# A change to a kernel

A Trainium2 kernel in raw Bass. Each change is traced through the code before it is run; then its result is given, and at the end why.

## The inputs

The reference program's inputs, by name, type and shape:

~~~text
L0_attn_x: float32 [2, 512, 256]
L0_attn_qkv_w: float32 [3072, 256]
L0_attn_qkv_b: float32 [3072]
L0_attn_out_w: float32 [256, 2048]
L0_attn_out_b: float32 [256]
L0_attn_sinks: float32 [32]
L0_ffn_ln1_w: float32 [256]
L0_ffn_wq: float32 [256, 2048]
L0_ffn_wk: float32 [256, 512]
L0_ffn_wv: float32 [256, 512]
L0_ffn_wo: float32 [2048, 256]
L0_ffn_ln2_w: float32 [256]
L0_ffn_gate_w: float32 [256, 8]
L0_ffn_w1: float32 [8, 256, 1024]
L0_ffn_w2: float32 [8, 1024, 256]
L0_ffn_w3: float32 [8, 256, 1024]
L0_c: float32 [2, 256]
L0_wmod: float32 [256, 1536]
~~~

## The kernel

This version passes the check below. Parts that the changes do not touch are left out, as marked.

~~~python
from contextlib import ExitStack
import concourse.bass as bass
from concourse import mybir
F32 = mybir.dt.float32
F32R = mybir.dt.float32r
U32 = mybir.dt.uint32
I32 = mybir.dt.int32
ALU = mybir.AluOpType
ACT = mybir.ActivationFunctionType
P = 128
BATCH, SEQ, D = 2, 512, 256
NT = BATCH * SEQ // P
TB = SEQ // P
KC = D // P
HD = 64
HALF = HD // 2
NKV, QM = 8, 4
HQ = QM * HD
# ... lines 19 to 26 left out
MAXT = ((MAXP + 1) * TP + XT * P + P - 1) // P - 2
# ... lines 28 to 33 left out
SEGU = NKV * TB
NU = 4 * SEGU
QUAD = 4 * TB
NQUAD = NU // QUAD
NG = NU // TB
def windowed(u):
    return u < 2 * SEGU
def keys(u):
    return min(u % TB + 1, 2) if windowed(u) else u % TB + 1
def first_key(u):
    return u % TB - keys(u) + 1
KT = [0]
for _u in range(NU):
# ... lines 47 to 52 stand in the diff
        return ("k", quad + 1, m - 6) if quad + 1 < NQUAD else None
    for first, part in ((0, 2), (3, 3), (9, 4), (12, 5)):
        if m in (first, first + 1):
# ... lines 56 to 68 stand in the diff
    yield from (("q", 1, i) for i in range(2))
def by_scalar(item):
    kind, index, _ = item
# ... lines 72 to 76 left out
ITEM, HIGH, PAIR, OUT = {}, {}, {}, []
def count_items():
    every = list(prologue_items())
# ... lines 80 to 86 stand in the diff
        high += by_scalar(item)
        HIGH[item] = high
        if item[0] in "qk" and item[2] == 1:
# ... lines 90 to 101 stand in the diff
    kd = nc.dram_tensor("kd", (2, P, 4, SEQ), F32, kind="Internal").ap()
    ctx = ExitStack()
    with ctx:
# ... lines 105 to 109 left out
        def sem(name):
            return ctx.enter_context(nc.semaphore(name))
        N_CONST = 12
        idn = sb("idn", [P, P])
        sink_b = sb("sink_b", [P, NKV * QM])
# ... lines 115 to 121 left out
        hb = sb("hb", [P, TB, D])
        hTh = sb("hTh", [P, KC, NT * P], F32R)
        hTl = sb("hTl", [P, KC, NT * P], F32R)
# ... lines 125 to 146 left out
        nmax = sb_att("nmax", [P, 4, QM])
        sums = sb_att("sums", [P, 4, QM])
        esin = sb_att("esin", [P, 4, QM])
# ... lines 150 to 152 left out
        wqraw = sb_att("wqraw", [P, KC, HQ])
        wkvraw = sb_att("wkvraw", [P, KC, 4 * HD])
        woraw = sb_att("woraw", [P, 2 * D])
        wqh = sb_att("wqh", [P, 2, KC, HQ], F32R)
        wql = sb_att("wql", [P, 2, KC, HQ], F32R)
        wkvh = sb_att("wkvh", [P, 2, KC, 4 * HD], F32R)
        wkvl = sb_att("wkvl", [P, 2, KC, 4 * HD], F32R)
        woh = sb_att("woh", [P, 2, 2 * D], F32R)
# ... lines 161 to 163 left out
        st = sb_att("st", [P, 2, 2, SEQ], F32R)
        tmp = sb_att("tmp", [P, 4, SEQ])
# ... lines 166 to 169 left out
        rdenx = sb_att("rdenx", [P, QM * HD])
        rS = sb_att("rS", [P, 2, 2 * P])
# ... lines 172 to 240 left out
        psO = bank("psO")
        psP = bank("psP")
# ... lines 243 to 248 left out
        ld_wq = sem("ld_wq")
        ld_wkv = sem("ld_wkv")
        ld_wo = sem("ld_wo")
        ld_q = sem("ld_q")
        ld_kt = sem("ld_kt")
        st_out = sem("st_out_of_stage")
# ... lines 255 to 270 left out
        v_h = sem("v_h")
        v_htl = sem("v_htl")
        v_pj = sem("v_pj")
        v_k0 = sem("v_k0")
        v_max = sem("v_max")
# ... lines 276 to 292 left out
        a_pj = sem("a_pj")
        a_exp = sem("a_exp")
        a_es = sem("a_es")
# ... lines 296 to 298 left out
        g_seq = sem("g_seq")
# ... lines 300 to 314 stand in the diff
        s_mod = sem("s_mod")
        s_trig = sem("s_trig")
        s_pj = sem("s_pj")
# ... lines 318 to 320 left out
        s_Y = sem("s_Y")
        s_rx = sem("s_rx")
        a_rx = sem("a_rx")
# ... lines 324 to 344 left out
        def wait(eng, signal, value):
            if value > 0:
                eng.wait_ge(signal, value)
        def apart(eng):
            eng.nop(nofuse=True)
# ... lines 350 to 358 left out
        def _(sp):
            def load_wq(g):
                wait(sp, g_wq, g)
                w = (w_attn if g < NG // 2 else w_ffn)[g % NKV].rearrange("p (k c) -> p k c", k=KC)
                for k in range(KC):
                    for r in range(2):
                        dst = wqraw[:, k, r * P:(r + 1) * P]
                        if g < NG // 2:
                            src = w[:, k, 0:HQ].rearrange("p (h r d) -> p h r d", h=QM, r=2)[:, :, r, :]
                            dst = dst.rearrange("p (h d) -> p h d", h=QM)
                        else:
                            src = w[:, k, r * P:(r + 1) * P]
                        sp.dma_start(dst, src).then_inc(ld_wq, 16)
# ... lines 372 to 383 left out
            def load_wo(g):
                wait(sp, g_wo, g)
                sp.dma_start(woraw[:, :], (wo_attn if g < NG // 2 else wo_ffn)[g % NKV]).then_inc(ld_wo, 16)
            def store_q(g):
                if g < NG // 2:
                    sp.wait_ge(g_pl, 2 * TURN["q", g])
                else:
                    sp.wait_ge(v_pj, ITEM["q", g, 1])
                wait(sp, ld_q, 64 * (g - 1))
                sp.dma_start(qd[g % 2], st[:, :, :, :].bitcast(F32).rearrange("p c r n -> p (c r) n")).then_inc(st_out, 16)
# ... lines 394 to 465 left out
            load_wq(1)
            store_q(0)
# ... lines 468 to 503 stand in the diff
            sp.wait_ge(v_slot, 1)
# ... lines 505 to 511 left out
        def _(pool):
            G = nc.gpsimd
            GA, GB = modb[:, :, 2 * D:3 * D], modb[:, :, 5 * D:6 * D]
# ... lines 515 to 520 left out
            def gate_rows(m, piece):
                if piece == 0:
                    link(G.tensor_scalar(gsign, m, 0.0, 2.0, ALU.is_ge, ALU.mult))
                elif piece == 1:
                    link(G.tensor_scalar(gsign, gsign, 1.0, None, ALU.subtract))
                elif piece == 2:
                    link(G.tensor_tensor(m, m, gsign, ALU.mult))
                elif piece == 3:
# ... lines 529 to 585 stand in the diff
                G.tensor_tensor(ol[:, u % 2, :], oS[:, u % 2, :], oh[:, u % 2, :], ALU.subtract).then_inc(g_ol, 1)
            def spread(u):
                pool.wait_ge(v_rden, u + 1)
                wait(pool, s_rx, u)
                apart(pool)
                G.tensor_copy(rdenx[:, :].rearrange("p (h d) -> p h d", h=QM),
                              rden[:, u % 4, :].unsqueeze(2).broadcast_to([P, QM, HD])).then_inc(g_rx, 1)
            def residual(t):
                pool.wait_ge(v_ye, t + 1)
                apart(pool)
# ... lines 596 to 655 stand in the diff
            for t in range(NT):
# ... lines 657 to 670 left out
        def _(pe):
            mm = nc.tensor.matmul
            turn = nc.tensor.transpose
# ... lines 674 to 682 left out
            def turn_trig():
                pe.wait_ge(ld_k, 16 * (N_CONST + 16))
                for i in range(2):
                    pe.wait_ge(a_trig, i + 1)
# ... lines 687 to 701 stand in the diff
                    for w, a in ((wqh, hTh), (wqh, hTl), (wql, hTh)):
# ... lines 703 to 713 stand in the diff
                    for w, a in ((wkvh, hTh), (wkvh, hTl), (wkvl, hTh)):
# ... lines 715 to 725 stand in the diff
                if bias and quad == 0 and t == 0:
# ... lines 727 to 733 left out
                if bias:
# ... lines 735 to 755 stand in the diff
                g = u // TB
                if j == 0 and u % TB == 0:
                    pe.wait_ge(ld_q, 64 * (g + 1))
                    pe.wait_ge(ld_kt, 64 * min(g + 1, NG // 2) + 32 * max(g + 1 - NG // 2, 0))
# ... lines 760 to 766 left out
            def turn_probs(u, k):
                kt = KT[u] + k + 1
                if k == 0:
                    pe.wait_ge(a_exp, QM * (u + 1))
                wait(pe, v_pl, kt - 2)
                for j in range(QM):
                    last = turn(psX[kt % 2][:, j * P:(j + 1) * P], probs(u, j)[:, k * P:(k + 1) * P], idn[:, :])
# ... lines 774 to 783 stand in the diff
                if k == 0:
                    wait(pe, v_os, u)
                    if u % QUAD < TB:
                        pe.wait_ge(v_pj, ITEM["v", u // QUAD, u % TB])
# ... lines 788 to 799 left out
            def out_project(u):
# ... lines 801 to 808 left out
                for i in range(2):
                    for a, w in ((oh, woh), (ol, woh), (oh, wol)):
                        last = mm(psY[t // 2][:, t % 2 * D:(t % 2 + 1) * D], a[:, u % 2, i * P:(i + 1) * P],
                                  w[:, g % 2, i * D:(i + 1) * D], start=(first and n == 0),
                                  stop=(g % NKV == NKV - 1 and n == 5), skip_group_check=True)
# ... lines 814 to 884 stand in the diff
                project_k(0, i)
            for t in range(TB):
                project_v(0, t)
            for n in range(2, 3 * BATCH):
# ... lines 889 to 895 stand in the diff
                    step_causal(u)
            def logits(t):
                n = 0
                for k in range(KC):
                    for a in (hTh, hTl):
                        n += 1
                        last = mm(psS[0][:, t * 2 * NE:(t + 1) * 2 * NE], a[:, k, t * P:(t + 1) * P], gw[:, k, :],
# ... lines 903 to 909 stand in the diff
            for t in range(TB, NT):
                pe.wait_ge(v_h, 4 * TB + t + 1)
                wait(pe, v_pl, KT[NU])
# ... lines 913 to 991 left out
        def _(act):
            copy = lambda o, i: nc.scalar.activation(o, i, ACT.Copy)
# ... lines 994 to 997 left out
            def high(item):
# ... lines 999 to 1006 stand in the diff
                    if index == 0 and part == 0:
# ... lines 1008 to 1014 left out
            def exp_head(u, j):
                act.wait_ge(v_max, QM * u + j + 1)
                if j == 0:
                    wait(act, v_rden, u - 3)
                pj = probs(u, j)
# ... lines 1020 to 1026 stand in the diff
                kt = KT[u] + k + 1
                act.wait_ge(s_X, kt)
                wait(act, s_PV, kt - 2)
                copy(pTh[:, kt % 2, :], psX[kt % 2][:, :]).then_inc(a_ph, 1)
            def scale_of(u):
                act.wait_ge(s_rx, u + 1)
                wait(act, v_os, u - 1)
                copy(rS[:, u % 2, :], psP[:, 0:2 * P]).then_inc(a_rx, 1)
            def out_hi(u):
                act.wait_ge(v_os, u + 1)
                wait(act, s_Y, u - 1)
                copy(oh[:, u % 2, :], oS[:, u % 2, :]).then_inc(a_oh, 1)
            squared = [0]
# ... lines 1040 to 1053 left out
            def between(u):
# ... lines 1055 to 1072 left out
                    if r == 9:
                        root(5, b)
# ... lines 1075 to 1132 stand in the diff
            for j in range(4):
                for r in range(2):
# ... lines 1135 to 1138 left out
            act.wait_ge(ld_k, 16 * (N_CONST + 16))
            for i, src in ((0, costok), (1, sintok)):
# ... lines 1141 to 1148 stand in the diff
            act.wait_ge(v_seq, 1)
            copy(biasv[0:33, :], biasraw).then_inc(a_bias, 1)
            act.wait_ge(g_zero, 1)
            act.wait_ge(v_k0, 2)
# ... lines 1153 to 1160 stand in the diff
                else:
                    step_causal(u)
# ... lines 1163 to 1220 left out
        def _(dve):
# ... lines 1222 to 1231 left out
            SA, CA, GA, SB, CB, GB = (modb[:, :, i * D:(i + 1) * D] for i in range(6))
# ... lines 1233 to 1249 left out
            def rope(pair, part):
                kind, index = pair
# ... lines 1252 to 1264 left out
                ins.then_inc(v_pj, 1)
            def low(item):
# ... lines 1267 to 1275 stand in the diff
                    V.tensor_tensor(lo, psP[:, 0:4 * HD].rearrange("p (g d) -> p g d", g=4), hi, ALU.subtract).then_inc(v_pj, 1)
                else:
                    V.tensor_tensor(st[:, 1, part, :], psP[:, :], st[:, 0, part, :], ALU.subtract).then_inc(v_pj, 1)
            def take(item):
                if by_scalar(item):
                    low(item)
                else:
                    rope(item[:2], item[2])
            def mask_max(u, j):
                h = QM * u + j
                n = keys(u) * P
                dve.wait_ge(s_S, h + 1)
                if j == 0 and u >= TB:
                    dve.wait_ge(s_X, KT[u - TB + 1])
# ... lines 1290 to 1295 stand in the diff
                if windowed(u):
                    dve.wait_ge(a_es, u + 1)
                    V.tensor_tensor(den[:, u % 4, :], sums[:, u % 4, :], esink[:, u % 4, :], ALU.add).then_inc(v_den, 1)
                    dve.wait_ge(v_den, u + 1)
                    d = den
                V.reciprocal(rden[:, u % 4, :], d[:, u % 4, :]).then_inc(v_rden, 1)
            def probs_lo(u, k):
                kt = KT[u] + k + 1
                dve.wait_ge(a_ph, kt)
                V.tensor_tensor(pTl[:, kt % 2, :], psX[kt % 2][:, :], pTh[:, kt % 2, :], ALU.subtract).then_inc(v_pl, 1)
            def scale_out(u):
                dve.wait_ge(s_PV, KT[u + 1])
                wait(dve, g_ol, u - 1)
                dve.wait_ge(a_rx, u + 1)
                V.tensor_tensor(oS[:, u % 2, :], psO[:, 0:2 * P], rS[:, u % 2, :], ALU.mult).then_inc(v_os, 1)
            def take_y(n):
# ... lines 1312 to 1314 left out
                src = psY[t // 2][:, t % 2 * D:(t % 2 + 1) * D]
# ... lines 1316 to 1358 left out
            def expert_features(t):
# ... lines 1360 to 1414 stand in the diff
            for row in (0, 32):
# ... lines 1416 to 1430 left out
            link(V.tensor_scalar(CA, CA, 1.0, None, ALU.add))
# ... lines 1432 to 1440 stand in the diff
            rope(("q", 0), 1)
# ... lines 1442 to 1593 left out
    low = half * math.log(icl / (beta * 2 * math.pi)) / math.log(theta)
    high = half * math.log(icl / (alpha * 2 * math.pi)) / math.log(theta)
# ... lines 1596 to 1606 left out
    before = np.where(j <= i, NEG, 0.0)
# ... lines 1608 to 1612 left out
def kernel(L0_attn_x, L0_attn_qkv_w, L0_attn_qkv_b, L0_attn_out_w, L0_attn_out_b, L0_attn_sinks,
# ... lines 1614 to 1625 left out
    nq, nk = NKV * HQ, NKV * HD
# ... lines 1627 to 1652 left out
    for name, a in ins.items():
        arrays[f"in_{name}"] = np.ascontiguousarray(a)
        args.append(nc.dram_tensor(f"in_{name}", a.shape, mybir.dt.from_np(a.dtype), kind="ExternalInput").ap())
    for name in ("xg", "yg"):
        args.append(nc.dram_tensor(name, ((MAXT + 2) * P, D), F32, kind="Internal").ap())
# ... lines 1658 to 1661 left out
~~~

## The check

Each version is built for the chip and then run in the instruction-level simulator with its race detector on. The run must end, and the outputs must be finite and agree with the reference within bounds. A version can fail by a data race, a semaphore race, a deadlock, NaN or inf, wrong values, a read of memory that it has not written, or a refusal by the build. The simulator fills memory that was never written with NaN and refuses most reads of bytes that still belong to an earlier tile. The race detector takes semaphore waits and drains, with what follows from them, as order. Queue order serves between TensorE's matmuls and transposes, except in the row-tile case below; on another engine it does not order a compute instruction's write after an earlier compute instruction's read, whatever the distance. It also counts as data races, when nothing orders them, two engines on one PSUM bank and 32-partition quadrant, reads included; two matmuls from different row tiles of one tiling mode into one bank and quadrant; and two Pool instructions in which different Q7 cores both read or both write the same 16 partitions, the cores being counted from each operand's start partition. A wait on an engine's compute instruction covers its earlier compute instructions. Most reads of SBUF or PSUM bytes last written under another tensor's name are refused, padding included.

## Change 1, to the kernel above

~~~diff
--- before.py
+++ after.py
@@ -47,6 +47,8 @@
     KT.append(KT[-1] + keys(_u))
 def ahead(u):
     quad, m = divmod(u, QUAD)
+    if u % SEGU in (15, 18):
+        return ("f", 2 * (u // SEGU + 1) + (u % SEGU == 18), 0)
     if m in (5, 8, 11, 14):
         return ("v", quad + 1, m // 3 - 1) if quad + 1 < NQUAD else None
     if m in (6, 7):
@@ -56,13 +58,8 @@
             g = 4 * quad + part
             return ("q", g, m - first) if g < NG else None
     return None
-def turned(u):
-    seg, r = divmod(u, SEGU)
-    if r not in (14, 15):
-        return ()
-    return tuple(TB * (seg + 1) + 2 * (r - 14) + i for i in range(2))
 def prologue_items():
-    yield from (("f", t, 0) for t in range(TB))
+    yield from (("f", n, 0) for n in range(2))
     yield from (("q", 0, i) for i in range(2))
     yield from (("k", 0, i) for i in range(2))
     yield from (("v", 0, t) for t in range(TB))
@@ -80,7 +77,6 @@
     for u in range(NU):
         if ahead(u):
             every.append(ahead(u))
-        every += [("f", n, 0) for n in turned(u)]
     high = 0
     for p, item in enumerate(every):
         ITEM[item] = p + 1
@@ -90,12 +86,10 @@
             PAIR[item[:2]] = len(PAIR)
             OUT.append((OUT[-1] if OUT else 0) + (0 if item[:2] == ("k", 0) else 16))
 count_items()
-BANKED = []
-for _u in range(NU):
-    _n = BANKED[-1] if BANKED else sum(1 for _ in prologue_items())
-    BANKED.append(_n + (1 if ahead(_u) else 0) + len(turned(_u)))
 WPAIRS = [k for k in PAIR if not by_scalar((k[0], k[1], 0)) and k != ("k", 0)]
 TURN = {k: n + 1 for n, k in enumerate(WPAIRS)}
+def turns(u):
+    return 0 <= u < NU and ahead(u) is not None and ahead(u)[2] == 1 and ahead(u)[:2] in TURN
 def build(nc, x, w_attn, wo_attn, b_attn, outb, sinks, w_ffn, wo_ffn, ln1, ln2, gate, w_moe,
           cT, wmod, rope_cos, rope_sin, mask_win, mask_causal, ident, expert_ids, before, xg, yg, out):
     qd = nc.dram_tensor("qd", (2, P, 4, SEQ), F32, kind="Internal").ap()
@@ -300,15 +294,15 @@
         g_zero = sem("g_zero")
         g_pad = sem("g_pad")
         g_x = sem("g_x")
-        g_wqh = sem("g_wqh")
+        a_wqh = sem("a_wqh")
         g_wq = sem("g_wq")
-        g_wkvh = sem("g_wkvh")
+        a_wkvh = sem("a_wkvh")
         g_wkv = sem("g_wkv")
-        g_woh = sem("g_woh")
+        a_woh = sem("a_woh")
         g_wo = sem("g_wo")
-        g_es = sem("g_es")
+        v_es = sem("v_es")
         g_pa = sem("g_pa")
-        g_ph = sem("g_ph")
+        a_rh = sem("a_rh")
         g_pl = sem("g_pl")
         g_ol = sem("g_ol")
         g_rx = sem("g_rx")
@@ -468,36 +462,100 @@
             place_q(0)
             store_k(0)
             place_k(0)
-            load_wo(1)
             load_wq(2)
             load_wkv(1, 0)
             store_q(1)
             place_q(1)
             load_wq(3)
-            def step(u):
+            load_wkv(1, 1)
+            def place(g):
+                place_k(g)
+                place_q(g)
+            def step_window(u):
                 quad, m = divmod(u, QUAD)
-                g = u // TB
-                for at, part in ((3, 2), (5, 3), (12, 4), (15, 5)):
-                    if m == at and 4 * quad + part < NG:
-                        store_q(4 * quad + part)
-                if m % TB == 0 and g + 1 < NG:
-                    place_k(g + 1)
-                    if g >= 1:
+                g = 4 * quad
+                if m == 0:
+                    if quad:
+                        store_q(g + 1)
+                        place_k(g + 1)
                         place_q(g + 1)
-                if m == 1 and quad + 1 < NQUAD:
-                    load_wkv(quad + 1, 1)
-                for at, part in ((2, 4), (5, 5), (11, 6), (14, 7)):
-                    if m == at and 4 * quad + part < NG:
-                        load_wq(4 * quad + part)
-                if m == 3 and quad + 2 < NQUAD:
+                    else:
+                        place_k(1)
+                if m == 2:
+                    load_wq(g + 4)
+                if m == 3:
+                    load_wo(g + 1)
+                if m == 4:
                     load_wkv(quad + 2, 0)
-                if m == 9 and quad + 1 < NQUAD:
+                    store_q(g + 2)
+                    place(g + 2)
+                if m == 6:
+                    load_wq(g + 5)
+                if m == 7:
+                    load_wo(g + 2)
+                    store_q(g + 3)
+                if m == 8:
+                    place(g + 3)
+                if m == 10:
                     store_k(quad + 1)
-                for at, part in ((1, 1), (5, 2), (11, 3), (14, 4)):
-                    if m == at and 1 < 4 * quad + part < NG:
-                        load_wo(4 * quad + part)
+                    load_wq(g + 6)
+                if m == 11:
+                    load_wo(g + 3)
+                if m == 12:
+                    place_k(g + 4)
+                    load_wkv(quad + 2, 1)
+                if m == 13:
+                    store_q(g + 4)
+                    place_q(g + 4)
+                if m == 14:
+                    load_wq(g + 7)
+                if m == 15:
+                    load_wo(g + 4)
+            def step_causal(u):
+                quad, m = divmod(u, QUAD)
+                g = 4 * quad
+                more = quad + 1 < NQUAD
+                if m == 0:
+                    place(g + 1)
+                if m == 2:
+                    store_q(g + 2)
+                    if more:
+                        load_wq(g + 4)
+                    load_wo(g + 1)
+                if m == 4:
+                    place(g + 2)
+                    if quad + 2 < NQUAD:
+                        load_wkv(quad + 2, 0)
+                if m == 5:
+                    store_q(g + 3)
+                    if more:
+                        load_wq(g + 5)
+                if m == 7:
+                    load_wo(g + 2)
+                if m == 8:
+                    if more:
+                        store_k(quad + 1)
+                    place(g + 3)
+                if m == 10 and more:
+                    load_wq(g + 6)
+                if m == 11:
+                    if more:
+                        store_q(g + 4)
+                    load_wo(g + 3)
+                if m == 12:
+                    if more:
+                        place(g + 4)
+                    if quad + 2 < NQUAD:
+                        load_wkv(quad + 2, 1)
+                if m == 14 and more:
+                    store_q(g + 5)
+                    load_wq(g + 7)
+                    load_wo(g + 4)
             for u in range(NU):
-                step(u)
+                if u < 2 * SEGU - QUAD // 2:
+                    step_window(u)
+                else:
+                    step_causal(u)
             sp.wait_ge(s_ht, TB)
             sp.dma_start(before_s[:, :], before).then_inc(ld_before, 16)
             load_expert(0, range(NPC))
@@ -529,57 +587,41 @@
                     link(G.tensor_scalar(m, m, 0.25, None, ALU.max))
                 else:
                     link(G.tensor_tensor(m, m, gsign, ALU.mult))
-            def split_wq(g):
-                pool.wait_ge(ld_wq, 64 * (g + 1))
-                if g >= 2:
-                    pool.wait_ge(s_pj, ITEM["q", g - 2, 1])
-                apart(pool)
-                G.tensor_copy(wqh[:, g % 2, :, :], wqraw[:, :, :]).then_inc(g_wqh, 1)
-                pool.wait_ge(g_wqh, g + 1)
+            def low_wq(g):
+                pool.wait_ge(a_wqh, g + 1)
                 apart(pool)
                 G.tensor_tensor(wql[:, g % 2, :, :], wqraw[:, :, :], wqh[:, g % 2, :, :], ALU.subtract).then_inc(g_wq, 1)
-            def split_wkv(quad, which):
-                pool.wait_ge(ld_wkv, 64 * (2 * quad + which + 1))
-                if quad:
-                    pool.wait_ge(s_pj, ITEM["v", quad - 1, TB - 1] if which else ITEM["k", quad - 1, 1])
-                apart(pool)
-                G.tensor_copy(wkvh[:, which, :, :], wkvraw[:, :, :]).then_inc(g_wkvh, 1)
-                pool.wait_ge(g_wkvh, 2 * quad + which + 1)
+            def low_wkv(quad, which):
+                pool.wait_ge(a_wkvh, 2 * quad + which + 1)
                 apart(pool)
                 G.tensor_tensor(wkvl[:, which, :, :], wkvraw[:, :, :], wkvh[:, which, :, :], ALU.subtract).then_inc(g_wkv, 1)
-            def split_wo(g):
-                pool.wait_ge(ld_wo, 16 * (g + 1))
-                if g >= 2:
-                    pool.wait_ge(s_Y, TB * (g - 1))
-                apart(pool)
-                G.tensor_copy(woh[:, g % 2, :], woraw[:, :]).then_inc(g_woh, 1)
-                pool.wait_ge(g_woh, g + 1)
+            def low_wo(g):
+                pool.wait_ge(a_woh, g + 1)
                 apart(pool)
                 G.tensor_tensor(wol[:, g % 2, :], woraw[:, :], woh[:, g % 2, :], ALU.subtract).then_inc(g_wo, 1)
-            def rope_high(pair):
-                n = TURN[pair]
+            def low_weights(u):
+                quad, m = divmod(u, QUAD)
+                for at, part in ((0, 3), (4, 4), (8, 5), (12, 6)):
+                    if m == at and 4 * quad + part < NG:
+                        low_wq(4 * quad + part)
+                for at, part in ((1, 0), (5, 1), (9, 2), (13, 3)):
+                    if m == at and 4 * quad + part > 0:
+                        low_wo(4 * quad + part)
+                if m == 2 and quad + 1 < NQUAD:
+                    low_wkv(quad + 1, 1)
+                if m == 10 and quad + 2 < NQUAD:
+                    low_wkv(quad + 2, 0)
+            def rope_sum(pair):
                 pool.wait_ge(v_pj, ITEM[pair + (1,)])
                 apart(pool)
                 G.tensor_tensor(tmp[:, 0, :], tmp[:, 0, :], tmp[:, 1, :], ALU.subtract).then_inc(g_pa, 1)
                 G.tensor_tensor(tmp[:, 2, :], tmp[:, 2, :], tmp[:, 3, :], ALU.add).then_inc(g_pa, 1)
-                if PAIR[pair] > 0:
-                    pool.wait_ge(st_out, OUT[PAIR[pair] - 1])
-                pool.wait_ge(g_pa, 2 * n)
-                apart(pool)
-                G.tensor_copy(st[:, 0, 0, :], tmp[:, 0, :]).then_inc(g_ph, 1)
-                G.tensor_copy(st[:, 0, 1, :], tmp[:, 2, :]).then_inc(g_ph, 1)
             def rope_low(pair):
                 n = TURN[pair]
-                pool.wait_ge(g_ph, 2 * n)
-                apart(pool)
-                G.tensor_tensor(st[:, 1, 0, :], tmp[:, 0, :], st[:, 0, 0, :], ALU.subtract).then_inc(g_pl, 1)
-                G.tensor_tensor(st[:, 1, 1, :], tmp[:, 2, :], st[:, 0, 1, :], ALU.subtract).then_inc(g_pl, 1)
-            def sink_in(u):
-                pool.wait_ge(v_max, QM * (u + 1))
-                wait(pool, a_es, u - 3)
-                apart(pool)
-                g = u // TB % NKV
-                G.tensor_tensor(esin[:, u % 4, :], sink_b[:, g * QM:(g + 1) * QM], nmax[:, u % 4, :], ALU.add).then_inc(g_es, 1)
+                for r in range(2):
+                    pool.wait_ge(a_rh, 2 * n - 1 + r)
+                    apart(pool)
+                    G.tensor_tensor(st[:, 1, r, :], tmp[:, 2 * r, :], st[:, 0, r, :], ALU.subtract).then_inc(g_pl, 1)
             def out_low(u):
                 pool.wait_ge(a_oh, u + 1)
                 apart(pool)
@@ -596,60 +638,37 @@
                 link(G.tensor_tensor(yN[:, t, :], yN[:, t, :], GA[:, t // TB, :], ALU.mult))
                 G.tensor_tensor(xN[:, t, :], xN[:, t, :], yN[:, t, :], ALU.add).then_inc(g_x, 1)
             def step(u):
-                quad, m = divmod(u, QUAD)
                 seg, r = divmod(u, SEGU)
-                if 0 <= u - 1 < 2 * SEGU:
-                    sink_in(u - 1)
                 if 0 <= u - 4 < NU:
                     out_low(u - 4)
-                if 0 <= u - 2 < NU:
-                    spread(u - 2)
+                if seg in (1, 2) and 3 <= r < 3 + TB:
+                    residual(TB * (seg - 1) + r - 3)
+                if turns(u - 1):
+                    rope_low(ahead(u - 1)[:2])
                 if u < NU:
-                    for at, pair in ((2, ("q", 4 * quad + 2)), (5, ("q", 4 * quad + 3)), (8, ("k", quad + 1)),
-                                     (11, ("q", 4 * quad + 4)), (14, ("q", 4 * quad + 5))):
-                        if pair in TURN and m == at:
-                            rope_high(pair)
-                        if pair in TURN and m == at + 1:
-                            rope_low(pair)
-                    if m == 0:
-                        split_wo(4 * quad) if quad else None
-                        if quad + 1 < NQUAD:
-                            split_wkv(quad + 1, 0)
-                    if m == 1:
-                        split_wq(4 * quad + 3)
-                    if m == 3 and quad + 1 < NQUAD:
-                        split_wkv(quad + 1, 1)
-                    if m == 4:
-                        split_wo(4 * quad + 1)
-                        if quad + 1 < NQUAD:
-                            split_wq(4 * quad + 4)
-                    if m == 10:
-                        split_wo(4 * quad + 2)
-                        if quad + 1 < NQUAD:
-                            split_wq(4 * quad + 5)
-                    if m == 13:
-                        split_wo(4 * quad + 3)
-                        if quad + 1 < NQUAD:
-                            split_wq(4 * quad + 6)
-                    if seg in (1, 2) and 3 <= r < 3 + TB:
-                        residual(TB * (seg - 1) + r - 3)
-                    if seg in (0, 2) and 20 <= r < 25:
-                        gate_rows(GA if seg == 0 else GB, r - 20)
+                    low_weights(u)
+                if turns(u):
+                    rope_sum(ahead(u)[:2])
+                if 0 <= u - 1 < NU:
+                    spread(u - 1)
+                if seg in (0, 2) and 20 <= r < 25:
+                    gate_rows(GA if seg == 0 else GB, r - 20)
             G.memset(sq[:, :], 0.0).then_inc(g_zero, 1)
-            split_wq(0)
-            split_wkv(0, 0)
-            split_wkv(0, 1)
+            low_wq(0)
+            low_wkv(0, 0)
+            low_wkv(0, 1)
             pads = vpad[:, :, :, :, 0:8 * HD].rearrange("p a c t (g x) -> p (a c t) g x", x=2 * HD)[:, :, :, 0:HD]
             G.memset(pads.bitcast(F32), 0.0)
             G.memset(vpad[:, :, :, :, 8 * HD:9 * HD].rearrange("p a c t x -> p (a c t) x").bitcast(F32), 0.0).then_inc(g_pad, 1)
-            rope_high(("q", 0))
+            rope_sum(("q", 0))
             rope_low(("q", 0))
-            split_wq(1)
-            split_wo(0)
-            rope_high(("q", 1))
+            low_wq(1)
+            low_wo(0)
+            rope_sum(("q", 1))
             rope_low(("q", 1))
-            split_wq(2)
-            for u in range(NU + 4):
+            low_wkv(1, 0)
+            low_wq(2)
+            for u in range(NU + 5):
                 step(u)
             pool.wait_ge(v_slot, 1)
             pool.wait_ge(st_zero, 16 * 15)
@@ -687,15 +706,13 @@
                     for t in range(TB):
                         last = turn(psX[i][:, t * P:(t + 1) * P], tmp[:, 2 + i, t * P:(t + 1) * P], idn[:, :])
                     last.then_inc(s_trig, 1)
-            def begin_item(item, u=None):
+            def begin_item(item):
                 wait(pe, v_pj, ITEM[item] - 1)
-                if u is not None and u >= 2:
-                    pe.wait_ge(a_rx, min(u - 1, NU))
-            def project_q(g, i, u=None):
-                begin_item(("q", g, i), u)
+            def project_q(g, i):
+                begin_item(("q", g, i))
                 seg = g // NKV
                 pe.wait_ge(g_wq, g + 1)
-                pe.wait_ge(v_pj, ITEM["f", TB * (seg + 1) - 1, 0])
+                pe.wait_ge(v_pj, ITEM["f", 2 * seg + 1, 0])
                 b = seg % BATCH
                 n = 0
                 for k in range(KC):
@@ -703,11 +720,11 @@
                         n += 1
                         last = mm(psP[:, :], w[:, g % 2, k, i * P:(i + 1) * P], a[:, k, b * SEQ:(b + 1) * SEQ], start=(n == 1), stop=(n == 3 * KC))
                 last.then_inc(s_pj, 1)
-            def project_k(quad, i, u=None):
-                begin_item(("k", quad, i), u)
+            def project_k(quad, i):
+                begin_item(("k", quad, i))
                 seg = quad // 2
                 pe.wait_ge(g_wkv, 2 * quad + 1)
-                pe.wait_ge(v_pj, ITEM["f", TB * (seg + 1) - 1, 0])
+                pe.wait_ge(v_pj, ITEM["f", 2 * seg + 1, 0])
                 b = seg % BATCH
                 n = 0
                 for k in range(KC):
@@ -715,11 +732,11 @@
                         n += 1
                         last = mm(psP[:, :], w[:, 0, k, i * P:(i + 1) * P], a[:, k, b * SEQ:(b + 1) * SEQ], start=(n == 1), stop=(n == 3 * KC))
                 last.then_inc(s_pj, 1)
-            def project_v(quad, t, u=None):
-                begin_item(("v", quad, t), u)
+            def project_v(quad, t):
+                begin_item(("v", quad, t))
                 seg = quad // 2
                 pe.wait_ge(g_wkv, 2 * quad + 2)
-                pe.wait_ge(v_pj, ITEM["f", TB * (seg + 1) - 1, 0])
+                pe.wait_ge(v_pj, ITEM["f", 2 * seg + 1, 0])
                 at = (seg % BATCH * TB + t) * P
                 n = 0
                 bias = seg < 2
@@ -735,21 +752,24 @@
                     c = quad % 2 * 4 * HD
                     last = mm(psP[:, 0:4 * HD], pick[:, :], biasv[:, c:c + 4 * HD], start=False, stop=True)
                 last.then_inc(s_pj, 1)
-            def turn_features(n, u=None):
-                begin_item(("f", n, 0), u)
-                pe.wait_ge(v_h, n + 1)
-                src = hb[:, n % TB, :]
+            def turn_features(n):
+                begin_item(("f", n, 0))
+                pe.wait_ge(v_h, 2 * n + 2)
                 for k in range(KC):
-                    last = turn(psP[:, k * P:(k + 1) * P], src[:, k * P:(k + 1) * P], idn[:, :])
+                    for i in range(2):
+                        last = turn(psP[:, (2 * k + i) * P:(2 * k + i + 1) * P],
+                                    hb[:, (2 * n + i) % TB, k * P:(k + 1) * P], idn[:, :])
                 last.then_inc(s_pj, 1)
-            def project(item, u):
+            def project(item):
                 kind, index, part = item
                 if kind == "q":
-                    project_q(index, part, u)
+                    project_q(index, part)
                 elif kind == "k":
-                    project_k(index, part, u)
+                    project_k(index, part)
+                elif kind == "v":
+                    project_v(index, part)
                 else:
-                    project_v(index, part, u)
+                    turn_features(index)
             def scores(u, j):
                 h = QM * u + j
                 wait(pe, v_max, h - 1)
@@ -774,10 +794,8 @@
                 last.then_inc(s_X, 1)
             def turn_scale(u):
                 pe.wait_ge(g_rx, u + 1)
-                pe.wait_ge(v_pj, BANKED[min(u + 1, NU - 1)])
-                wait(pe, a_rx, u)
                 for i in range(2):
-                    last = turn(psP[:, i * P:(i + 1) * P], rdenx[:, i * P:(i + 1) * P], idn[:, :])
+                    last = turn(psO[:, (2 + i) * P:(3 + i) * P], rdenx[:, i * P:(i + 1) * P], idn[:, :])
                 last.then_inc(s_rx, 1)
             def values(u, k):
                 kt = KT[u] + k + 1
@@ -814,71 +832,65 @@
                         n += 1
                 last.then_inc(s_Y, 1)
             def step_window(u):
-                item = ahead(u) if u < NU else None
-                old = 0 <= u - 2 < NU
-                nk = keys(u - 2) if old else 0
+                nk = keys(u - 2) if u >= 2 else 0
+                scores(u, 0)
                 if nk > 0:
                     turn_probs(u - 2, 0)
-                if 0 <= u - 3 < NU:
-                    values(u - 3, keys(u - 3) - 1)
-                scores(u, 0)
-                scores(u, 1)
-                if old:
-                    turn_scale(u - 2)
+                if u >= 3 and keys(u - 3) > 1:
+                    values(u - 3, 0)
                 if nk > 1:
                     turn_probs(u - 2, 1)
-                if item:
-                    project(item, u)
-                if 0 <= u - 4 < NU:
-                    out_project(u - 4)
+                if u >= 3:
+                    values(u - 3, keys(u - 3) - 1)
+                scores(u, 1)
+                if u >= 3:
+                    turn_scale(u - 3)
                 scores(u, 2)
+                if u >= 5:
+                    out_project(u - 5)
                 scores(u, 3)
-                if nk > 1:
-                    values(u - 2, 0)
-                for n in turned(u):
-                    turn_features(n, u)
+                if ahead(u):
+                    project(ahead(u))
             def step_causal(u):
                 now = u < NU
-                item = ahead(u) if now else None
                 nk = keys(u - 2) if u - 2 < NU else 0
                 if now:
                     scores(u, 0)
                 if nk > 0:
                     turn_probs(u - 2, 0)
-                    turn_scale(u - 2)
                 if now:
                     scores(u, 1)
+                if u == 2 * SEGU:
+                    values(u - 3, 0)
+                if u - 3 < NU:
+                    values(u - 3, keys(u - 3) - 1)
+                if now:
+                    scores(u, 2)
+                if u - 3 < NU:
+                    turn_scale(u - 3)
                 if nk > 1:
                     turn_probs(u - 2, 1)
-                if u - 3 < NU:
-                    values(u - 3, keys(u - 3) - 1)
-                if item:
-                    project(item, u)
-                if u - 4 < NU:
-                    out_project(u - 4)
+                if now:
+                    scores(u, 3)
+                if now and ahead(u):
+                    project(ahead(u))
                 if nk > 2:
                     turn_probs(u - 2, 2)
-                if now:
-                    scores(u, 2)
                 if nk > 1:
                     values(u - 2, 0)
+                if nk > 2:
+                    values(u - 2, 1)
                 if nk > 3:
                     turn_probs(u - 2, 3)
-                if nk > 2:
-                    values(u - 2, 1)
-                if now:
-                    scores(u, 3)
+                out_project(u - 5)
                 if nk > 3:
                     values(u - 2, 2)
-                if now:
-                    for n in turned(u):
-                        turn_features(n, u)
             pe.wait_ge(v_cb, KC * BATCH)
             modulation(0)
             modulation(1)
             turn_trig()
-            for t in range(TB):
-                turn_features(t)
+            for n in range(2):
+                turn_features(n)
             for i in range(2):
                 project_q(0, i)
             for i in range(2):
@@ -889,7 +901,7 @@
                 modulation(n)
             for i in range(2):
                 project_q(1, i)
-            for u in range(NU + 4):
+            for u in range(NU + 5):
                 if u < 2 * SEGU:
                     step_window(u)
                 else:
@@ -903,7 +915,7 @@
                                   start=(t == 0 and n == 1), stop=(n == 2 * KC), skip_group_check=True)
                 last.then_inc(s_rt, 1)
             pe.wait_ge(v_gate, 1)
-            pe.wait_ge(v_pj, ITEM["f", 5 * TB - 1, 0])
+            pe.wait_ge(v_pj, ITEM["f", 9, 0])
             pe.wait_ge(v_max, QM * NU)
             for t in range(TB):
                 logits(t)
@@ -999,8 +1011,8 @@
                 kind, index, part = item
                 act.wait_ge(s_pj, ITEM[item])
                 if kind == "f":
-                    t = index % NT
-                    copy(hTh[:, :, t * P:(t + 1) * P], psP[:, 0:D].rearrange("p (k n) -> p k n", k=KC)).then_inc(a_pj, 1)
+                    at = index % TB * 2 * P
+                    copy(hTh[:, :, at:at + 2 * P], psP[:, :].rearrange("p (k n) -> p k n", k=KC)).then_inc(a_pj, 1)
                 elif kind == "v":
                     if index >= 2:
                         act.wait_ge(s_PV, KT[QUAD * (index - 1)])
@@ -1020,7 +1032,7 @@
                 nc.scalar.activation(pj, pj, ACT.Exp, bias=nmax[:, u % 4, j:j + 1], scale=-1.0,
                                      accum_out=sums[:, u % 4, j:j + 1]).then_inc(a_exp, 1)
             def sink_exp(u):
-                act.wait_ge(g_es, u + 1)
+                act.wait_ge(v_es, u + 1)
                 wait(act, v_den, u - 3)
                 nc.scalar.activation(esink[:, u % 4, :], esin[:, u % 4, :], ACT.Exp).then_inc(a_es, 1)
             def probs_hi(u, k):
@@ -1075,58 +1087,93 @@
                 if seg == 4 and r in (2, 4):
                     for i in range(2):
                         square(TB + r - 2 + i, (v_ye, 3 * TB + r - 1 + i))
+            def high_wq(g):
+                act.wait_ge(ld_wq, 64 * (g + 1))
+                if g >= 2:
+                    act.wait_ge(s_pj, ITEM["q", g - 2, 1])
+                copy(wqh[:, g % 2, :, :], wqraw[:, :, :]).then_inc(a_wqh, 1)
+            def high_wkv(quad, which):
+                act.wait_ge(ld_wkv, 64 * (2 * quad + which + 1))
+                if quad:
+                    act.wait_ge(s_pj, ITEM["v", quad - 1, TB - 1] if which else ITEM["k", quad - 1, 1])
+                copy(wkvh[:, which, :, :], wkvraw[:, :, :]).then_inc(a_wkvh, 1)
+            def high_wo(g):
+                act.wait_ge(ld_wo, 16 * (g + 1))
+                if g >= 2:
+                    act.wait_ge(s_Y, TB * (g - 1))
+                copy(woh[:, g % 2, :], woraw[:, :]).then_inc(a_woh, 1)
+            def high_weights(u):
+                quad, m = divmod(u, QUAD)
+                for at, part in ((0, 3), (4, 4), (8, 5), (12, 6)):
+                    if m == at and 4 * quad + part < NG:
+                        high_wq(4 * quad + part)
+                for at, part in ((1, 0), (5, 1), (9, 2), (13, 3)):
+                    if m == at and 4 * quad + part > 0:
+                        high_wo(4 * quad + part)
+                if m == 2 and quad + 1 < NQUAD:
+                    high_wkv(quad + 1, 1)
+                if m == 10 and quad + 2 < NQUAD:
+                    high_wkv(quad + 2, 0)
+            def rope_high(pair):
+                n = TURN[pair]
+                if PAIR[pair] > 0:
+                    act.wait_ge(st_out, OUT[PAIR[pair] - 1])
+                for r in range(2):
+                    act.wait_ge(g_pa, 2 * n - 1 + r)
+                    copy(st[:, 0, r, :], tmp[:, 2 * r, :]).then_inc(a_rh, 1)
             def step_window(u):
                 item = ahead(u)
                 nk = keys(u - 2) if u >= 2 else 0
-                if u >= 1:
-                    sink_exp(u - 1)
+                high_weights(u)
                 if nk > 0:
                     probs_hi(u - 2, 0)
                 exp_head(u, 0)
                 if u >= 3:
-                    out_hi(u - 3)
-                if nk > 0:
-                    scale_of(u - 2)
+                    scale_of(u - 3)
                 if nk > 1:
                     probs_hi(u - 2, 1)
+                if u >= 4:
+                    out_hi(u - 4)
                 exp_head(u, 1)
+                exp_head(u, 2)
                 if item and by_scalar(item):
                     high(item)
-                exp_head(u, 2)
+                if u >= 1:
+                    sink_exp(u - 1)
+                if turns(u - 1):
+                    rope_high(ahead(u - 1)[:2])
                 exp_head(u, 3)
                 between(u)
-                for n in turned(u):
-                    high(("f", n, 0))
             def step_causal(u):
                 now = u < NU
-                item = ahead(u) if now else None
                 nk = keys(u - 2) if u - 2 < NU else 0
+                if now:
+                    high_weights(u)
+                if nk > 0:
+                    probs_hi(u - 2, 0)
+                if now:
+                    exp_head(u, 0)
+                if u - 3 < NU:
+                    scale_of(u - 3)
+                if now:
+                    exp_head(u, 1)
                 if u == 2 * SEGU:
                     sink_exp(u - 1)
-                if now:
-                    exp_head(u, 0)
-                if nk > 0:
-                    probs_hi(u - 2, 0)
-                    scale_of(u - 2)
                 if nk > 1:
                     probs_hi(u - 2, 1)
                 if now:
-                    exp_head(u, 1)
-                if u - 3 < NU:
-                    out_hi(u - 3)
-                if item:
-                    high(item)
+                    exp_head(u, 2)
                 if nk > 2:
                     probs_hi(u - 2, 2)
+                if now and ahead(u):
+                    high(ahead(u))
                 if nk > 3:
                     probs_hi(u - 2, 3)
                 if now:
-                    exp_head(u, 2)
                     exp_head(u, 3)
+                if u - 4 < NU:
+                    out_hi(u - 4)
                 between(u)
-                if now:
-                    for n in turned(u):
-                        high(("f", n, 0))
             act.wait_ge(ld_c, 32)
             nc.scalar.activation(cE[:, :], cS[:, :], ACT.Exp, scale=-1.0).then_inc(a_ec, 1)
             b_q = b_attn.rearrange("(g c) -> c g", c=QKV)
@@ -1141,8 +1188,11 @@
                 copy(tmp[:, 2 + i, :].rearrange("p (t j d) -> p t j d", t=TB, j=4),
                      src[:, :, HALF:HD].unsqueeze(2).broadcast_to([P, TB, 4, HALF])).then_inc(a_trig, 1)
             root(0, None)
-            for t in range(TB):
-                high(("f", t, 0))
+            high_wq(0)
+            high_wkv(0, 0)
+            for n in range(2):
+                high(("f", n, 0))
+            high_wkv(0, 1)
             for i, dst in ((0, cosT), (1, sinT)):
                 act.wait_ge(s_trig, i + 1)
                 copy(dst[:, :], psX[i][:, :]).then_inc(a_trig, 1)
@@ -1153,8 +1203,14 @@
             for r in range(2):
                 act.wait_ge(v_k0, 2 + r)
                 copy(st0[:, 0, r, :], tmp0[:, 2 * r, :]).then_inc(a_k0, 1)
+            rope_high(("q", 0))
             for t in range(TB):
                 high(("v", 0, t))
+            high_wq(1)
+            high_wo(0)
+            rope_high(("q", 1))
+            high_wkv(1, 0)
+            high_wq(2)
             for u in range(NU + 5):
                 if u < 2 * SEGU:
                     step_window(u)
@@ -1267,9 +1323,9 @@
                 kind, index, part = item
                 dve.wait_ge(a_pj, HIGH[item])
                 if kind == "f":
-                    t = index % NT
-                    V.tensor_tensor(hTl[:, :, t * P:(t + 1) * P], psP[:, 0:D].rearrange("p (k n) -> p k n", k=KC),
-                                    hTh[:, :, t * P:(t + 1) * P], ALU.subtract).then_inc(v_pj, 1)
+                    at = index % TB * 2 * P
+                    V.tensor_tensor(hTl[:, :, at:at + 2 * P], psP[:, :].rearrange("p (k n) -> p k n", k=KC),
+                                    hTh[:, :, at:at + 2 * P], ALU.subtract).then_inc(v_pj, 1)
                 elif kind == "v":
                     lo, hi = (vpad[:, index % 2, c, part, HD:9 * HD].rearrange("p (g x) -> p g x", x=2 * HD)[:, :, 0:HD]
                               for c in (1, 0))
@@ -1290,6 +1346,11 @@
                 apart(dve)
                 V.tensor_tensor_reduce(probs(u, j), psS[j % 2][:, 0:n], mcau[:, SEQ - n:], -SCALE, 3e38,
                                        ALU.add, ALU.min, nmax[:, u % 4, j:j + 1]).then_inc(v_max, 1)
+            def sink_in(u):
+                dve.wait_ge(v_max, QM * (u + 1))
+                wait(dve, a_es, u - 3)
+                g = u // TB % NKV
+                V.tensor_tensor(esin[:, u % 4, :], sink_b[:, g * QM:(g + 1) * QM], nmax[:, u % 4, :], ALU.add).then_inc(v_es, 1)
             def denominator(u):
                 dve.wait_ge(a_exp, QM * (u + 1))
                 d = sums
@@ -1360,55 +1421,51 @@
                 V.scalar_tensor_tensor(rows_of(t), yN[:, t, :], rs[:, t:t + 1], ln2_b[:, :],
                                        ALU.mult, ALU.mult).then_inc(v_h, 1)
             def step_window(u):
-                item = ahead(u)
                 nk = keys(u - 2) if u >= 2 else 0
-                if u >= 1:
-                    denominator(u - 1)
+                if u >= 1 and ahead(u - 1):
+                    take(ahead(u - 1))
                 mask_max(u, 0)
+                if u >= 2:
+                    denominator(u - 2)
                 mask_max(u, 1)
+                mask_max(u, 2)
                 if nk > 0:
                     probs_lo(u - 2, 0)
+                if u >= 1:
+                    sink_in(u - 1)
                 if u >= 3:
                     scale_out(u - 3)
-                if item:
-                    take(item)
-                mask_max(u, 2)
                 if nk > 1:
                     probs_lo(u - 2, 1)
                 mask_max(u, 3)
                 between(u)
-                for n in turned(u):
-                    low(("f", n, 0))
             def step_causal(u):
                 now = u < NU
-                item = ahead(u) if now else None
                 nk = keys(u - 2) if u - 2 < NU else 0
+                if now and ahead(u - 1):
+                    take(ahead(u - 1))
+                if u - 3 < NU and keys(u - 3) > 3:
+                    probs_lo(u - 3, 3)
                 if now:
                     mask_max(u, 0)
-                if u - 1 < NU:
-                    denominator(u - 1)
-                if now:
                     mask_max(u, 1)
                 if nk > 0:
                     probs_lo(u - 2, 0)
+                if u == 2 * SEGU:
+                    sink_in(u - 1)
+                if now:
+                    mask_max(u, 2)
+                if u - 3 < NU:
+                    scale_out(u - 3)
+                if u - 2 < NU:
+                    denominator(u - 2)
                 if nk > 1:
                     probs_lo(u - 2, 1)
-                if u - 3 < NU:
-                    scale_out(u - 3)
-                if item:
-                    take(item)
                 if now:
-                    mask_max(u, 2)
+                    mask_max(u, 3)
                 if nk > 2:
                     probs_lo(u - 2, 2)
-                if now:
-                    mask_max(u, 3)
-                if nk > 3:
-                    probs_lo(u - 2, 3)
                 between(u)
-                if now:
-                    for n in turned(u):
-                        low(("f", n, 0))
             link(V.memset(biasv[:, :].bitcast(F32), 0.0))
             link(V.memset(pick[:, :].bitcast(F32), 0.0))
             link(V.memset(ones[:, :], 1.0))
@@ -1432,9 +1489,8 @@
             finish_root(0, slice(0, NT))
             for t in range(TB):
                 modulate(hb[:, t, :], xN, t, CA, SA).then_inc(v_h, 1)
-                if t:
-                    low(("f", t - 1, 0))
-            low(("f", TB - 1, 0))
+            for n in range(2):
+                low(("f", n, 0))
             dve.wait_ge(ld_k, 16 * (N_CONST + 16))
             dve.wait_ge(a_trig, 4)
             rope(("q", 0), 0)
~~~

### Trace

1. The diff, hunk by hunk.
 - `ahead`: returns an "f" item at `u % SEGU in (15, 18)`. `turned` is removed. The prologue has two f items, each two tiles wide.
 - `count_items` and `BANKED`: `turned` entries go, `BANKED` goes, `turns(u)` is new.
 - Semaphores: `g_wqh/g_wkvh/g_woh/g_es/g_ph` become `a_wqh/a_wkvh/a_woh/v_es/a_rh`.
 - SP: prologue loads reordered; `step` becomes `step_window` and `step_causal`.
 - Pool: the splits keep only the low halves; `rope_sum` and `rope_low` replace the rope work; `sink_in` leaves; `step` is reordered, with `spread(u - 1)`.
 - PE: `begin_item` loses its `a_rx` wait; f waits use `2 * seg + 1`; `turn_features` fills all of `psP`; `turn_scale` writes `psO[:, (2 + i) * P:...]`, without its `BANKED` and `a_rx` waits; both steps are reordered; the logits wait uses f 9.
 - ACT: f copies are 2P wide; `sink_exp` waits `v_es`; `high_*` and `rope_high` are added; steps and prologue are reordered.
 - DVE: wide f lows, `sink_in`, items taken one step later, `probs_lo(u - 3, 3)`, prologue f lows after the modulation.

2. Item numbering. TB = 4, KC = 2, SEGU = 32, QUAD = 16, NU = 128, NG = 32. Do the f slots collide with others? 15 gives m = 15 and 18 gives m = 2. The other items use m = 5, 8, 11, 14 (v), 6, 7 (k) and 0, 1, 3, 4, 9, 10, 12, 13 (q). No collision. First trips: u = 15 gives f 2, u = 18 gives f 3. Last: u = 111 gives f 8, u = 114 gives f 9, which matches the logits' `ITEM["f", 9, 0]`. The next segment's first projection is k at r = 22, after r = 18.

3. Feature widths. `psP[:, (2 * k + i) * P:...]` reaches 4 × 128 = 512 fp32, one bank. `at = index % TB * 2 * P` gives 0, 256, 512, 768, and 768 + 256 = 1024 = NT*P. Item n carries tiles 2n and 2n+1, and the wait is `v_h >= 2 * n + 2`. The producer schedule in DVE `between` is left out, so its timing is not judged.

4. Weight splits. Does a raw buffer get overwritten before the low half reads it? `low_wq` waits `a_wqh >= g + 1`, which follows ACT's wait on `ld_wq`, and `load_wq` waits `g_wq >= g`. Low weights for g = 3 run at Pool step 0; `load_wq(4)` waits `g_wq >= 4` at SP m = 2. The high copy for g >= 2 waits `s_pj` on `ITEM["q", g - 2, 1]`, before its slot `g % 2` is rewritten. `high_wo(2)` at u = 9 needs `s_Y >= 4`, given by `out_project(3)` at PE step 8. This closes.

5. Rope split. `rope_sum` increments `g_pa` twice; ACT waits `2 * n - 1 + r`, then increments `a_rh`; Pool waits `a_rh >= 2 * n - 1 + r` and subtracts. For q 2, `turns(1)` holds: Pool sums at step 1 once DVE takes `ahead(1)` at step 2, ACT copies at step 2, Pool finishes at step 2. No cycle shows here.

6. Sink path. `sink_in(u-1)` at DVE step u waits `v_max >= 4u`; ACT's `sink_exp(u-1)` at step u waits `v_es >= u`; `denominator(u-2)` at step u waits `a_es >= u - 1`, from ACT step u-1. Consistent.

7. Scale path, new bank. The writer is `turn(psO[:, (2 + i) * P:(3 + i) * P], rdenx...)`, columns 256 to 511. Does it disturb an open accumulation in `psO`? `turn_scale(u - 3)` follows `values(u - 3, keys(u - 3) - 1)` in both steps, and the next group starts later on PE. `values(u, 0)` waits `v_os >= u`, so DVE has finished with the earlier output. No partial sum is lost.

8. Scale path, reader. The printed `scale_of` lies between the ACT hunks ending at old line 1026 and starting at 1075, so it is unaltered: `act.wait_ge(s_rx, u + 1)`, `wait(act, v_os, u - 1)`, `copy(rS[:, u % 2, :], psP[:, 0:2 * P]).then_inc(a_rx, 1)`. It still reads `psP`, while the transposes land in `psO`. So `rS` would get 256 columns of the latest projection, not the reciprocal denominators. Before the change, `begin_item` waited `a_rx` so that a projection could not enter `psP` beneath this read. That wait is gone.

9. Is the read ordered against the next `psP` write by some other route? Take u = 3, the first trip. PE step 3: `turn_scale(0)` raises `s_rx` to 1, then `scores(3, 2)`, `scores(3, 3)`, `project(ahead(3))` = q 3 part 0, which writes all of `psP`. ACT step 3: `probs_hi(1, 0)`, `exp_head(3, 0)`, `scale_of(0)`. Waits on PE between:
 - `scores(3, 3)`: h = 15, so `v_max >= 14`, reached at `mask_max(3, 1)`. In DVE step 3 that precedes `scale_out(0)`, the only printed DVE wait on `a_rx`.
 - `project_q`: `v_pj >= ITEM["q", 3, 0] - 1`, met by the take of `ahead(1)` in DVE step 2 (`ahead(2)` is None); `g_wq >= 4`, met at Pool step 0; and f 1, long done.
 - `out_project(u-5)` does not run at u = 3.
 The DVE work up to `mask_max(3, 1)` includes `denominator(1)`, whose waits are `a_exp >= 8` and `a_es >= 2`, both from ACT step 2 or before. None covers `scale_of(0)`.

10. Reverse direction: could the read be forced after the projection? `scale_of(0)` waits only `s_rx >= 1`, raised before `project`. So ACT's read and PE's write of the same `psP` columns have no edge either way. The Trainium skill's PSUM page says a TensorE write and a ScalarE read on one bank and quadrant at once are a collision, and that guarding must go by bank and quadrant. Later trips repeat it: step 4 has `scale_of(1)` against q 3 part 1; step 5 has `scale_of(2)` against v part 0. DVE's takes read `psP` with no printed order against ACT either.

11. Remaining places. `spread(u)` waits `s_rx >= u`, so the single `rdenx` is safe. The bodies of `place_q` and `place_k` are left out; their first trips and those of `store_q` before u = 3 show no printed cycle. DVE's `take(ahead(u - 1))` at step 64 covers the crossing into the causal part.

12. Ranking. The missing order on `psP` is there at the first scale read, u = 3, on every schedule. The wrong `rS` contents from the same line would show only at the final comparison, and are finite. No earlier deadlock follows from the printed lines. The forecast is a data race between ACT's `scale_of` read of `psP` and PE's next projection.

Verdict before the run: it fails with a data race (chance of passing: 3 in 100).

### Result

The version failed with a data race.

~~~text
PsumBankConflict: PSUM bank conflict (core 0): PE WRITE(psP) and the earlier Activation READ(psP) both use PSUM bank 5, partitions 0-31, and nothing orders them: the earlier instruction is Activation instruction #65 and engine PE is only synchronized with Activation instructions through #59.
Prior Instruction I-12412 : ACT Activation wait:S[s_rx]>=1 out=[dt.float32@rS_set:[[512, 128], [1, 256]]] in=[dt.float32@psP_set:[[512, 128], [1, 256]], 0, 1, 0] func=ActivationFunctionType.Copy  update:S[a_rx]++1
Current Instruction I-2952 :  PE Matmult wait:S[v_pj]>=2 out=[dt.float32@psP_set:[[512, 128], [1, 512]]] in=[dt.float32r@hTh_set:[[2048, 128], [1, 512]], dt.float32r@wqh_set+512:[[1024, 128], [1, 128]]] start_tensor_calc=True stop_tensor_calc=False tile_size=(128, 128) tile_position=(0, 0) 
~~~

## Trying a fix

Steps 8 to 10 found it. The Activation read waiting `s_rx` >= 1 is `scale_of(0)`; the PE write, at `wqh_set+512` (slot 1) with `v_pj` >= 2 for f 1, is q 3 part 0. The reader must follow `turn_scale` into `psO`, columns 256 to 511.

~~~diff
--- before.py
+++ after.py
@@ -1044,5 +1044,5 @@
                 act.wait_ge(s_rx, u + 1)
                 wait(act, v_os, u - 1)
-                copy(rS[:, u % 2, :], psP[:, 0:2 * P]).then_inc(a_rx, 1)
+                copy(rS[:, u % 2, :], psO[:, 2 * P:4 * P]).then_inc(a_rx, 1)
             def out_hi(u):
                 act.wait_ge(v_os, u + 1)
~~~

The copy now reads what `turn_scale` wrote and leaves `psP` alone. In `psO`, `s_rx` puts it after unit u's values and transposes, `scale_out(u)` waits `a_rx` before its own read, and `values(u + 1, 0)` waits `v_os`, so no two engines meet in that bank. The remaining risk is a second fault behind left-out lines, such as the waits in `rope` or the DMA placements; a pass is likelier than not. Chance of passing: 77 in 100.

The patched version passed the check.

The run confirms that nothing else in the version stops it in the simulator; the patched version was not run on a chip. The patch cures the fault: it adds no wait and gives up no part of the change, since the scale transposes stay in `psO` and projections still need no `a_rx`. The doubt over the waits in `rope` and the DMA placements rested on left-out lines; the pass settles it for the simulator.

## Why change 1 failed

The rule, in the message and in the Trainium skill's PSUM page, is that two engines on one bank and quadrant need order. Before the change, `begin_item`'s wait on `a_rx` gave it to the projections, and `turn_scale`'s own wait on `a_rx` to the next transposes.

On a chip an overlap raises an error and spoils the read; even without overlap `rS` holds projection data (not run).

The trace in hindsight. The forecast was right. Steps 8 and 9 decided it, and the message bears out the missing order.

Step 2 is false in "first projection is k at r = 22": m = 5 gives v part 0 at r = 21, still after r = 18.

Step 10 is false in "no printed order against ACT either": `low` has `dve.wait_ge(a_pj, HIGH[item])`, `scale_out` waits `a_rx` before the next step's take, and `exp_head(u, 0)`, which precedes `scale_of(u - 3)` on ACT, waits by `v_max` for `mask_max(u, 0)`, which follows that step's take on DVE.

Step 11's "covers the crossing" is empty: `ahead(63)` returns None, so nothing is taken at step 64.

The wrong `rS` contents come from the same line as the race, so the patched version mends both.

To carry over. When a change moves a PSUM result to another bank and drops the waits that kept the old bank free, check that every reader of that result moved too, and that no reader of the old bank relied on those waits.
